# A change to a kernel

A Trainium2 kernel in raw Bass. Each change is traced through the code before it is run; then its result is given, and at the end why.

## The inputs

The reference program's inputs, by name, type and shape:

~~~text
L0_attn_x: float32 [8, 512, 128]
L0_attn_mask: int32 [4, 256]
L0_attn_Wq: float32 [128, 128]
L0_attn_bq: float32 [128]
L0_attn_Wk: float32 [128, 128]
L0_attn_bk: float32 [128]
L0_attn_Wv: float32 [128, 128]
L0_attn_bv: float32 [128]
L0_attn_Wo: float32 [128, 128]
L0_attn_bo: float32 [128]
L0_ffn_sim_matrix: float32 [128, 16]
L0_ffn_gates: float32 [16]
L0_ffn_q_proj: float32 [16, 128, 64]
L0_ffn_k_proj: float32 [16, 128, 64]
L0_ffn_v_proj: float32 [16, 128, 64]
L0_ffn_o_proj: float32 [16, 64, 128]
~~~

## The kernel

This version passes the check below. Parts that the changes do not touch are left out, as marked.

~~~python
from contextlib import ExitStack
import concourse.bass as bass
from concourse import mybir
F32 = mybir.dt.float32
F16 = mybir.dt.float16
BF16 = mybir.dt.bfloat16
ALU = mybir.AluOpType
ACT = mybir.ActivationFunctionType
AX = mybir.AxisListType
P = 128
BIG = 1.0e30
LN_EPS = 1e-5
NORM_EPS = 1e-12
DEN_EPS = 1e-6
def due(count):
    return not isinstance(count, int) or count > 0
class Chain:
    def __init__(self, engine, semaphore, per_pass, index):
        self.engine, self.semaphore, self.n = engine, semaphore, 0
        self.per_pass, self.index = per_pass, index
    def step(self, instruction):
        self.n += 1
        instruction.then_inc(self.semaphore, 1)
        self.engine.wait_ge(self.semaphore, self.index * self.per_pass + self.n)
    def end(self):
        assert self.n == self.per_pass, self.n
def build(nc, x_in, wq_in, bq_in, wk_in, bk_in, wv_in, bv_in, wo_in, bo_in,
          sim_in, gates_in, eq_in, ek_in, ev_in, eo_in, out):
    B, T, D = x_in.shape
    E, _, HD = eq_in.shape
    NT = T // P
    C = 32
    CT = P // C
    NC = T // C
    H, M = 16, 8
    G = 4
    S4 = H // G
    M1 = M + 1
    VW = H * M1
    W3 = 3 * HD
    PAIRS = E // 2
    YN = NT * PAIRS
# ... lines 43 to 48 left out
    with ctx:
        def sb(name, shape, dt=F32):
            return ctx.enter_context(nc.sbuf_tensor(name, shape, dt))
        def sem(name):
            return ctx.enter_context(nc.semaphore(name))
        ident = sb("ident", [P, P])
        ident_bf = sb("ident_bf", [P, P], BF16)
        ones = sb("ones", [P, P])
        future_bf = sb("future_bf", [P, P], BF16)
        past = sb("past", [P, C])
        place_mask = sb("place_mask", [P, S4])
        block_mask = sb("block_mask", [P, VW])
        pair_sel = sb("pair_sel", [P, PAIRS, 2, HD], BF16)
        rank = sb("rank", [P, E])
        half = sb("half", [P, NT])
        neg_half = sb("neg_half", [P, NT])
        half16 = sb("half16", [P, E])
        stage = sb("stage", [P, E, W3])
        w3_hi = sb("w3_hi", [P, E, W3], F16)
        w3_lo = sb("w3_lo", [P, E, W3], F16)
        lin_w = sb("lin_w", [P, 3, D])
        lin_hi = sb("lin_hi", [P, 3, D], F16)
        lin_lo = sb("lin_lo", [P, 3, D], F16)
        wv_raw = sb("wv_raw", [P, D])
        bv_raw = sb("bv_raw", [P, D])
        bv_row = sb("bv_row", [P, D])
        bo_row = sb("bo_row", [P, D])
        bqk = sb("bqk", [P, 2])
        wo = sb("wo", [P, D])
        eo = sb("eo", [P, PAIRS, D])
        sim = sb("sim", [P, E])
        sim_sq = sb("sim_sq", [P, E])
        sim_r = sb("sim_r", [P, 4, E])
        sim_hi = sb("sim_hi", [P, E], F16)
        sim_lo = sb("sim_lo", [P, E], F16)
        gates = sb("gates", [P, E])
        sig = sb("sig", [P, 3, E])
        sigmoid = sb("sigmoid", [P, E])
# ... lines 87 to 93 left out
        xn = sb("xn", [P, NT, D])
        xt_hi = sb("xt_hi", [P, T], F16)
# ... lines 96 to 102 stand in the diff
        acc_v = sb("acc_v", [P, NT, 2, W3])
        acc_s = sb("acc_s", [P, NT, 2, W3])
        y_tmp = sb("y_tmp", [P, TMP, 2, W3])
        y_sum = sb("y_sum", [P, NT, 2, W3])
        qk = sb("qk", [P, NT, 2 * HD])
        v_dup = sb("v_dup", [P, NT, 2, HD])
# ... lines 109 to 112 left out
        q_groups = sb("q_groups", [P, NC, G, C])
        k_places = sb("k_places", [P, NC, S4, C])
        k_chunks = sb("k_chunks", [P, CT, NT, D])
        v_ones = sb("v_ones", [P, NT, S4, G, M1])
        v_blocks = sb("v_blocks", [P, NC, S4, G, M1])
        scores = sb("scores", [P, NT, CT * G * C])
        d_state = sb("d_state", [P, NC - 1, VW])
        state = sb("state", [P, NC, VW])
# ... lines 121 to 124 left out
        k_zero = sb("k_zero", [P, T])
# ... lines 126 to 132 left out
        rwo = sb("rwo", [P, 2, NT, E])
        rwo_parts = sb("rwo_parts", [P, NT, P], BF16)
# ... lines 135 to 138 left out
        out_sb = sb("out_sb", [P, NT, D])
        y_ps = [ctx.enter_context(nc.psum_tensor(f"y_ps{n}", [P, 2, 256], F32)) for n in range(2)]
# ... lines 141 to 153 stand in the diff
        x_loaded = sem("x_loaded")
# ... lines 155 to 165 left out
        gate_step = sem("gate_step")
        gate_arg_ready = sem("gate_arg_ready")
        gate_exp_ready = sem("gate_exp_ready")
        rw_ready = sem("rw_ready")
        y_ready = [sem("y_ready_v"), sem("y_ready_s")]
        y_added_v = sem("y_added_v")
# ... lines 172 to 214 left out
        xr_loaded = sem("xr_loaded")
# ... lines 216 to 222 stand in the diff
                body(1, True, True)
# ... lines 224 to 231 left out
        block = ctx.enter_context(nc.Block())
# ... lines 233 to 253 stand in the diff
                    sp.dma_start(x[:, :, :], x_of(b + 1)).then_inc(x_loaded, 16)
                if attn:
                    if due(b - 1):
                        sp.wait_ge(res_ready, b - 1)
                    sp.dma_start(x_res[:, :, :], x_of(b - 1)).then_inc(xr_loaded, 16)
                if due(b * NT):
                    sp.wait_ge(la_ready, b * NT)
                sp.wait_ge(v_ready, b + 1)
                for s in range(S4):
                    for j in range(CT):
                        sp.dma_start(v_blocks[C * s:C * s + C, j:NC:CT, s, :, :],
                                     v_ones[C * j:C * j + C, :, s, :, :]).then_inc(v_spread, 16)
                if attn:
                    if due(b):
                        sp.wait_ge(out_ready, b)
                    sp.dma_start(out_of(b - 1), out_sb[:, :, :]).then_inc(out_stored, 16)
            passes(body)(sp)
            sp.wait_ge(res_ready, B - 1)
            sp.dma_start(x_res[:, :, :], x_of(B - 1)).then_inc(xr_loaded, 16)
            sp.wait_ge(out_ready, B)
            sp.dma_start(out_of(B - 1), out_sb[:, :, :]).then_inc(out_stored, 16)
            sp.wait_ge(out_stored, 16 * B)
# ... lines 276 to 320 stand in the diff
                    pool.wait_ge(xn_ready, n * NT)
                g.tensor_tensor(rstd[:, :], var_eps[:, :], neg_half[:, :], ALU.pow).then_inc(rstd_ready, 1)
                pool.wait_ge(norm_sq_ready, n + 1)
                g.tensor_tensor(nrm[:, 2, :], nrm[:, 1, :], half[:, :], ALU.pow).then_inc(norm_ready, 1)
            def residual(a):
# ... lines 326 to 332 stand in the diff
            ADDS = 3
            def y_add(b, first, last):
                for n in range(first, last):
                    i, p = n // PAIRS, n % PAIRS
                    if p % 2 == 0 or p == 1:
                        continue
                    count = i * ADDS + (p - 3) // 2
                    pool.wait_ge(y_scaled_s, (b * NT * (PAIRS // 2) + i * (PAIRS // 2) + p // 2 + 1) * 2)
                    if due(b * NT * ADDS + count):
                        pool.wait_ge(y_added_s, b * NT * ADDS + count)
                    g.tensor_tensor(acc_s[:, i, :, :], acc_s[:, i, :, :],
                                    y_tmp[:, count % TMP, :, :], ALU.add).then_inc(y_added_s, 1)
# ... lines 345 to 362 left out
            def state_add(b, first, last):
                for c in range(first, last):
                    pool.wait_ge(d_masked, b * ND + c // DB + 1)
                    if c == 0:
                        if due(b * NT):
                            pool.wait_ge(la_ready, b * NT)
                    else:
                        if due(b * (NC - 1) + c):
                            pool.wait_ge(state_ready, b * (NC - 1) + c)
# ... lines 372 to 404 stand in the diff
                    act.wait_ge(y_ready[0], n * YN // 2)
                if due(n * YN // 2):
                    act.wait_ge(y_ready[1], n * YN // 2)
                if due(n):
                    act.wait_ge(logits_ready, n)
# ... lines 410 to 416 stand in the diff
                    if p % 2 == 0:
                        continue
                    act.wait_ge(rw_ready, b + 1)
                    act.wait_ge(y_ready[1], b * YN // 2 + n // 2 + 1)
# ... lines 421 to 427 left out
                    for u in range(2):
                        dst = acc_s[:, i, u, :] if p == 1 else y_tmp[:, count % TMP, u, :]
                        a_.activation(dst, y_view[1][:, u * W3:(u + 1) * W3], ACT.Copy,
                                      scale=rw[:, i, 2 * p + u:2 * p + u + 1]).then_inc(y_scaled_s, 1)
            def elu_pieces(b):
                for n in range(2):
# ... lines 434 to 436 left out
                    a_.activation(elu_e[:, n, :], g_ps[2 + n][:, :], ACT.Exp, bias=bqk[:, n:n + 1])\
                      .then_inc(elu_parts, 1)
                    a_.activation(elu_r[:, n, :], g_ps[2 + n][:, :], ACT.Relu, bias=bqk[:, n:n + 1])\
                      .then_inc(elu_parts, 1)
            def group_q(b):
# ... lines 442 to 448 stand in the diff
                                  q_t[rows, :].rearrange("p (c t) -> p c t", t=C), ACT.Copy)\
                      .then_inc(q_groups_ready, 1)
            def chunk_k(b):
# ... lines 452 to 454 left out
                for j in range(CT):
                    rows = slice(C * j, C * j + C)
# ... lines 457 to 480 left out
            def attn_out(a):
                act.wait_ge(attn_ready, a + 1)
                if due(a):
                    act.wait_ge(mixed_ready, a * PAIRS)
                a_.activation(attn_t[:, :], g_ps[0][:, :], ACT.Copy).then_inc(attn_t_ready, 1)
                act.wait_ge(rwo_tr_ready, a + 1)
                if due(a):
                    act.wait_ge(rwb_ready, a * PAIRS)
                a_.activation(rwo_t[:, :], g_ps[1].bitcast(BF16)[:, 0:T], ACT.Copy)\
                  .then_inc(rwo_t_ready, 1)
            def val_out(b):
                act.wait_ge(val_tr_ready, b + 1)
                if due(b):
# ... lines 494 to 500 stand in the diff
                y_scale(b, 0, 2)
                elu_pieces(b)
                y_scale(b, 2, 4)
                group_q(b)
                y_scale(b, 4, 6)
                if attn:
                    soft_exp(b - 1, 0)
                    soft_exp(b - 1, 1)
                y_scale(b, 6, 8)
# ... lines 510 to 530 stand in the diff
            passes(body)(act)
# ... lines 532 to 537 left out
            attn_out(a)
# ... lines 539 to 567 stand in the diff
                    last = v.bn_stats(stats[:, i, :], x[:, i, :])
                st.step(last)
                v.memset(wait_pad[:, :], 0.0)
                for i in range(NT):
# ... lines 572 to 577 stand in the diff
                v.tensor_scalar(nrm[:, 1, :], nrm[:, 4, :], float(D), None, ALU.mult)\
# ... lines 579 to 581 left out
                for i in range(NT):
                    v.tensor_scalar(xn[:, i, :], x[:, i, :], mv[:, i, 0:1], rstd[:, i:i + 1],
                                    ALU.subtract, ALU.mult).then_inc(xn_ready, 1)
                dve.wait_ge(norm_ready, n + 1)
                st.step(v.tensor_scalar(nrm[:, 0, :], nrm[:, 2, :], NORM_EPS, None, ALU.max))
                st.step(v.reciprocal(nrm[:, 3, :], nrm[:, 0, :]))
                st.end()
            STATS = 6
            def xt_low(n):
# ... lines 591 to 644 stand in the diff
                for n in range(first, last):
                    i, p = n // PAIRS, n % PAIRS
                    if p % 2:
                        continue
                    dve.wait_ge(y_ready[0], b * YN // 2 + n // 2 + 1)
# ... lines 650 to 696 left out
            def mask_scores(b, i):
                dve.wait_ge(score_ready, b * NT + i + 1)
                if due((b - 1) * NT + i + 1):
                    dve.wait_ge(la_ready, (b - 1) * NT + i + 1)
                v.tensor_tensor(scores[:, i, :].rearrange("p (a q) -> p a q", q=C),
                                g_ps[3 + i % 2][:, :].rearrange("p (a q) -> p a q", q=C),
                                past[:, :].unsqueeze(1).broadcast_to([P, CT * G, C]), ALU.mult)\
                 .then_inc(score_masked, 1)
# ... lines 705 to 728 left out
            def row_max(a, i):
                dve.wait_ge(s_ready, a * NT + i + 1)
                if due(a * NT):
                    dve.wait_ge(neg_max_ready, a * NT)
                v.tensor_reduce(smax[:, i:i + 1], g_ps[i % 2][:, 0:(i + 1) * P], AX.X, ALU.max)\
                 .then_inc(max_ready, 1)
                dve.wait_ge(max_ready, a * NT + i + 1)
                if due(a * NT):
                    dve.wait_ge(probs_ready, a * NT)
                v.tensor_scalar(neg_max[:, i:i + 1], smax[:, i:i + 1], -SCALE, None, ALU.mult)\
                 .then_inc(neg_max_ready, 1)
            def output_weights(a):
# ... lines 741 to 753 left out
            def mix(a, first, last):
                for p in range(first, last):
                    dve.wait_ge(rwb_ready, a * PAIRS + p + 1)
                    dve.wait_ge(attn_t_ready, a + 1)
                    if due(a * PAIRS + max(p - 1, 0)):
                        dve.wait_ge(pair_added, a * PAIRS + max(p - 1, 0))
                    v.tensor_tensor(mixed[:, p % 2, :], g_ps[p % 2][:, :], attn_t[:, :], ALU.mult)\
                     .then_inc(mixed_ready, 1)
            def finish(a):
                dve.wait_ge(pair_added, (a + 1) * PAIRS)
                dve.wait_ge(res_ready, a + 1)
                if due(a * 16):
# ... lines 766 to 780 stand in the diff
                elu(b)
                place_k(b)
                y_add(b, 4, 6)
                if attn:
# ... lines 785 to 827 stand in the diff
            a = B - 1
            v.tensor_copy(rw_prev[:, :, :], rw[:, :, :]).then_inc(rw_ready, 1)
            dve.wait_ge(rw_ready, B + 1)
            k_out(a)
            for i in range(NT):
                row_max(a, i)
            output_weights(a)
# ... lines 835 to 837 left out
        def _(pe):
            t_ = nc.tensor
            def product(dst, lhs, rhs, done=None, start=True):
                (lh, ll), (rh, rl) = lhs, rhs
                t_.matmul(dst, lh, rh, start=start, stop=False)
                t_.matmul(dst, lh, rl, start=False, stop=False)
# ... lines 844 to 849 stand in the diff
                return t[:, i * P:(i + 1) * P]
            def xn_transpose(n):
# ... lines 852 to 854 left out
                for i in range(NT):
                    last = t_.transpose(tile(g_ps[4], i), xn[:, i, :], ident[:, :])
                last.then_inc(xt_ready, 1)
            def gate_logits(n):
                pe.wait_ge(xt_lo_ready, n + 1)
                if due(n):
                    pe.wait_ge(val_t_ready, n)
                for i in range(NT):
                    product(g_ps[2][:, i * E:(i + 1) * E], (tile(xt_hi, i), tile(xt_lo, i)),
                            (sim_hi[:, :], sim_lo[:, :]), logits_ready if i == NT - 1 else None)
            def y_pairs(b, first, last):
# ... lines 866 to 877 left out
            def projections(b):
                pe.wait_ge(logits_read, b + 1)
                for n in range(2):
                    if n == 1:
                        if due(b * 2):
                            pe.wait_ge(val_ready, b * 2)
                    product(g_ps[2 + n][:, :], (lin_hi[:, n, :], lin_lo[:, n, :]),
                            (xt_hi[:, :], xt_lo[:, :]), proj_ready)
                pe.wait_ge(xt_lo_ready, b + 1)
                for i in range(NT):
                    product(tile(g_ps[4], i), (tile(xt_hi, i), tile(xt_lo, i)),
                            (lin_hi[:, 2, :], lin_lo[:, 2, :]), proj_ready if i == NT - 1 else None)
# ... lines 890 to 961 left out
            def qk_transpose(a):
                pe.wait_ge(qkv_ready, (a + 1) * NT * 2)
                if due(a * PAIRS):
                    pe.wait_ge(mixed_ready, a * PAIRS)
                for i in range(NT):
                    t_.transpose(tile(g_ps[0], i), qk[:, i, :], ident[:, :])
                    last = t_.transpose(g_ps[1][0:HD, i * P:(i + 1) * P], qk[:, i, HD:2 * HD], ident[:, :])
                last.then_inc(qk_tr_ready, 1)
            def soft_scores(a, i):
# ... lines 971 to 991 left out
            def attend(a):
# ... lines 993 to 1012 left out
            def add_pair(a, p):
                pe.wait_ge(mixed_ready, a * PAIRS + p + 1)
# ... lines 1015 to 1019 left out
            def output_pairs(a, first, last):
                for p in range(first, last):
                    if p == 0:
                        spread_weights(a, 0)
# ... lines 1024 to 1086 stand in the diff
            qk_transpose(a)
            soft_scores(a, 0)
            soft_scores(a, 1)
            soft_scores(a, 2)
            soft_scores(a, 3)
# ... lines 1092 to 1098 left out
def kernel(**inputs):
# ... lines 1100 to 1108 left out
        args.append(nc.dram_tensor(name, a.shape, _mybir.dt.from_np(a.dtype), kind="ExternalInput").ap())
    shape = inputs["L0_attn_x"].shape
# ... lines 1111 to 1114 left out
~~~

## The check

Each version is built for the chip and then run in the instruction-level simulator with its race detector on. The run must end, and the outputs must be finite and agree with the reference within bounds. A version can fail by a data race, a semaphore race, a deadlock, NaN or inf, wrong values, a read of memory that it has not written, or a refusal by the build. The simulator fills memory that was never written with NaN and refuses most reads of bytes that still belong to an earlier tile.

## Change 1, to the kernel above

~~~diff
--- before.py
+++ after.py
@@ -96,7 +96,7 @@
         xt_lo = sb("xt_lo", [P, T], F16)
         logit = sb("logit", [P, 2, NT, E])
         gmax = sb("gmax", [P, 8, NT])
-        gate = sb("gate", [P, 12, NT, E])
+        gate_sb = sb("gate_sb", [P, 11, NT, E])
         gexp = sb("gexp", [P, NT, E])
         rw = sb("rw", [P, NT, E])
         rw_prev = sb("rw_prev", [P, NT, E])
@@ -141,13 +141,20 @@
         out_ps = ctx.enter_context(nc.psum_tensor("out_ps", [P, NT, D], F32))
         g_ps = [ctx.enter_context(nc.psum_tensor(f"g_ps{n}", [P, 512], F32)) for n in range(5)]
         y_view = [t[:, :, :].rearrange("p a b -> p (a b)")[:, 0:2 * W3] for t in y_ps]
-        w_loaded = sem("w_loaded")
+        gate_loaded = sem("gate_loaded")
+        experts_loaded = sem("experts_loaded")
+        lin_loaded = sem("lin_loaded")
+        out_w_loaded = sem("out_w_loaded")
+        filled = sem("filled")
+        ident_ready = sem("ident_ready")
         const_step = sem("const_step")
         const_ready = sem("const_ready")
         dve_const_step = sem("dve_const_step")
-        dve_const_ready = sem("dve_const_ready")
-        act_const_ready = sem("act_const_ready")
+        w3_hi_ready = sem("w3_hi_ready")
         sim_norm = sem("sim_norm")
+        sim_ready = sem("sim_ready")
+        lin_ready = sem("lin_ready")
+        w3_ready = sem("w3_ready")
         sim_norm_read = sem("sim_norm_read")
         sim_root = sem("sim_root")
         gates_exp = sem("gates_exp")
@@ -216,7 +223,6 @@
         res_ready = sem("res_ready")
         out_ready = sem("out_ready")
         out_stored = sem("out_stored")
-        WEIGHTS = 11 + 3
         def passes(body):
             def run(engine):
                 body(0, False, True)
@@ -233,21 +239,15 @@
         @block.sync
         def _(sp):
             sp.dma_start(x[:, :, :], x_of(0)).then_inc(x_loaded, 16)
-            sp.dma_start(sim[:, :], sim_in).then_inc(w_loaded, 16)
-            sp.dma_start(gates[:, :], gates_in.partition_broadcast(P)).then_inc(w_loaded, 16)
-            sp.dma_start(lin_w[:, 0, :], wq_in).then_inc(w_loaded, 16)
-            sp.dma_start(lin_w[:, 1, :], wk_in).then_inc(w_loaded, 16)
-            sp.dma_start(wv_raw[:, :], wv_in).then_inc(w_loaded, 16)
-            sp.dma_start(bqk[:, 0:1], bq_in.rearrange("(p a) -> p a", a=1)).then_inc(w_loaded, 16)
-            sp.dma_start(bqk[:, 1:2], bk_in.rearrange("(p a) -> p a", a=1)).then_inc(w_loaded, 16)
-            sp.dma_start(bv_raw[:, :], bv_in.partition_broadcast(P)).then_inc(w_loaded, 16)
-            sp.dma_start(bo_row[:, :], bo_in.partition_broadcast(P)).then_inc(w_loaded, 16)
-            sp.dma_start(wo[:, :], wo_in).then_inc(w_loaded, 16)
+            sp.dma_start(sim[:, :], sim_in).then_inc(gate_loaded, 16)
+            sp.dma_start(gates[:, :], gates_in.partition_broadcast(P)).then_inc(gate_loaded, 16)
             for n, w in enumerate((eq_in, ek_in, ev_in)):
                 sp.dma_start(stage[:, :, n * HD:(n + 1) * HD],
-                             w.rearrange("e c d -> c e d")).then_inc(w_loaded, 16)
+                             w.rearrange("e c d -> c e d")).then_inc(experts_loaded, 16)
             sp.dma_start(eo[:, :, :], eo_in.rearrange("(p u) d c -> (u d) p c", u=2))\
-              .then_inc(w_loaded, 16)
+              .then_inc(out_w_loaded, 16)
+            sp.dma_start(wo[:, :], wo_in).then_inc(out_w_loaded, 16)
+            sp.dma_start(bo_row[:, :], bo_in.partition_broadcast(P)).then_inc(out_w_loaded, 16)
             def body(b, attn, norm):
                 if norm:
                     sp.wait_ge(xn_ready, (b + 1) * NT)
@@ -276,45 +276,15 @@
         @block.gpsimd
         def _(pool):
             g = nc.gpsimd
-            consts = Chain(pool, const_step, 40, 0)
-            for t in (ident, future_bf, pair_sel, q_groups, k_chunks, v_blocks, state,
-                      k_zero, rwo_parts):
-                consts.step(g.memset(t[tuple(slice(None) for _ in t.shape)], 0.0))
-            for t in (ones, past, place_mask, block_mask, v_ones):
-                consts.step(g.memset(t[tuple(slice(None) for _ in t.shape)], 1.0))
-            consts.step(g.memset(half[:, :], 0.5))
-            consts.step(g.memset(half16[:, :], 0.5))
-            consts.step(g.memset(neg_half[:, :], -0.5))
-            for e in range(E):
-                last = g.memset(rank[:, e:e + 1], float(E - e))
-            consts.step(last)
-            consts.step(g.affine_select(out=ident[:, :], in_=ident[:, :], compare_op=ALU.not_equal,
-                                        fill=1.0, base=0, pattern=[[-1, P]], channel_multiplier=1))
-            consts.step(g.tensor_copy(ident_bf[:, :], ident[:, :]))
-            consts.step(g.affine_select(out=future_bf[:, :], in_=future_bf[:, :], compare_op=ALU.is_ge,
-                                        fill=-BIG, base=0, pattern=[[-1, P]], channel_multiplier=1))
-            for s in range(S4):
-                rows = slice(C * s, C * s + C)
-                consts.step(g.affine_select(out=past[rows, :], in_=past[rows, :], compare_op=ALU.is_ge,
-                                            fill=0.0, base=0, pattern=[[1, C]], channel_multiplier=-1))
-                consts.step(g.affine_select(out=place_mask[rows, :], in_=place_mask[rows, :],
-                                            compare_op=ALU.is_ge, fill=0.0, base=0,
-                                            pattern=[[-M, S4]], channel_multiplier=1))
-                consts.step(g.affine_select(out=place_mask[rows, :], in_=place_mask[rows, :],
-                                            compare_op=ALU.is_ge, fill=0.0, base=M - 1,
-                                            pattern=[[M, S4]], channel_multiplier=-1))
-            view = block_mask[:, :].rearrange("p (s g m) -> p s g m", s=S4, g=G)
-            consts.step(g.affine_select(out=view, in_=view, compare_op=ALU.is_ge, fill=0.0, base=0,
-                                        pattern=[[-M, S4], [-M * S4, G], [0, M1]], channel_multiplier=1))
-            consts.step(g.affine_select(out=view, in_=view, compare_op=ALU.is_ge, fill=0.0, base=M - 1,
-                                        pattern=[[M, S4], [M * S4, G], [0, M1]], channel_multiplier=-1))
-            for part in range(3):
-                consts.step(g.affine_select(out=pair_sel[:, :, :, :], in_=pair_sel[:, :, :, :],
-                                            compare_op=ALU.not_equal, fill=1.0, base=-E * part,
-                                            pattern=[[-2, PAIRS], [-1, 2], [0, HD]], channel_multiplier=1))
-            g.memset(y_sum[:, 0, 0, 0:1], 0.0).then_inc(const_ready, 1)
-            pool.wait_ge(sim_norm_read, 1)
-            g.tensor_tensor(sim_r[:, 1, :], sim_r[:, 0, :], half16[:, :], ALU.pow).then_inc(sim_root, 1)
+            g.memset(ident[:, :], 0.0).then_inc(filled, 1)
+            g.memset(ones[:, :], 1.0)
+            g.memset(half[:, :], 0.5)
+            g.memset(half16[:, :], 0.5)
+            g.memset(neg_half[:, :], -0.5).then_inc(filled, 1)
+            pool.wait_ge(filled, 2)
+            g.affine_select(out=ident[:, :], in_=ident[:, :], compare_op=ALU.not_equal,
+                            fill=1.0, base=0, pattern=[[-1, P]], channel_multiplier=1)\
+             .then_inc(ident_ready, 1)
             def norm_powers(n):
                 pool.wait_ge(var_ready, n + 1)
                 if due(n * NT):
@@ -326,7 +296,7 @@
                 pool.wait_ge(xr_loaded, (a + 1) * 16)
                 if due(a):
                     pool.wait_ge(out_ready, a)
-                pool.wait_ge(w_loaded, 16 * WEIGHTS)
+                pool.wait_ge(out_w_loaded, 16 * 3)
                 g.tensor_tensor(res[:, :, :], x_res[:, :, :],
                                 bo_row[:, :].unsqueeze(1).broadcast_to([P, NT, D]), ALU.add)\
                  .then_inc(res_ready, 1)
@@ -372,33 +342,79 @@
                     g.tensor_tensor(state[:, c + 1, :], state[:, c, :], d_state[:, c, :], ALU.add)\
                      .then_inc(state_ready, 1)
             norm_powers(0)
+            pool.wait_ge(sim_norm_read, 1)
+            g.tensor_tensor(sim_r[:, 1, :], sim_r[:, 0, :], half16[:, :], ALU.pow).then_inc(sim_root, 1)
+            for e in range(E):
+                g.memset(rank[:, e:e + 1], float(E - e))
+            for t in (past, place_mask, block_mask):
+                g.memset(t[:, :], 1.0)
+            g.memset(v_ones[:, :, :, :, :], 1.0)
+            g.memset(pair_sel[:, :, :, :], 0.0)
+            g.memset(q_groups[:, :, :, :], 0.0)
+            g.memset(state[:, 0, :], 0.0)
+            g.memset(future_bf[:, :], 0.0).then_inc(filled, 1)
+            pool.wait_ge(filled, 3)
+            pool.wait_ge(ident_ready, 1)
+            consts = Chain(pool, const_step, 19, 0)
+            consts.step(g.tensor_copy(ident_bf[:, :], ident[:, :]))
+            consts.step(g.affine_select(out=future_bf[:, :], in_=future_bf[:, :], compare_op=ALU.is_ge,
+                                        fill=-BIG, base=0, pattern=[[-1, P]], channel_multiplier=1))
+            for s in range(S4):
+                rows = slice(C * s, C * s + C)
+                consts.step(g.affine_select(out=past[rows, :], in_=past[rows, :], compare_op=ALU.is_ge,
+                                            fill=0.0, base=0, pattern=[[1, C]], channel_multiplier=-1))
+            view = block_mask[:, :].rearrange("p (s g m) -> p s g m", s=S4, g=G)
+            for side, base in ((1, 0), (-1, M - 1)):
+                for s in range(S4):
+                    rows = slice(C * s, C * s + C)
+                    consts.step(g.affine_select(out=place_mask[rows, :], in_=place_mask[rows, :],
+                                                compare_op=ALU.is_ge, fill=0.0, base=base,
+                                                pattern=[[-side * M, S4]], channel_multiplier=side))
+                consts.step(g.affine_select(out=view, in_=view, compare_op=ALU.is_ge, fill=0.0, base=base,
+                                            pattern=[[-side * M, S4], [-side * M * S4, G], [0, M1]],
+                                            channel_multiplier=side))
+            for part in range(3):
+                consts.step(g.affine_select(out=pair_sel[:, :, :, :], in_=pair_sel[:, :, :, :],
+                                            compare_op=ALU.not_equal, fill=1.0, base=-E * part,
+                                            pattern=[[-2, PAIRS], [-1, 2], [0, HD]],
+                                            channel_multiplier=1))
+            consts.end()
+            g.memset(y_sum[:, 0, 0, 0:1], 0.0).then_inc(const_ready, 1)
             def body(b, attn, norm):
                 if attn:
                     residual(b - 1)
                 y_add(b, 0, 12)
-                state_add(b, 0, 6)
-                y_add(b, 12, 14)
-                state_add(b, 6, 12)
-                y_add(b, 14, 18)
-                state_add(b, 12, 15)
+                state_add(b, 0, 3)
+                y_add(b, 12, 16)
+                state_add(b, 3, 6)
                 if norm:
                     norm_powers(b + 1)
-                y_add(b, 18, 24)
+                state_add(b, 6, 9)
+                y_add(b, 16, 20)
+                state_add(b, 9, 12)
+                y_add(b, 20, 22)
+                state_add(b, 12, 15)
+                y_add(b, 22, 24)
                 y_finish(b, 0)
-                y_add(b, 24, 26)
+                y_add(b, 24, 28)
                 y_finish(b, 1)
-                y_add(b, 26, 28)
+                y_add(b, 28, 30)
                 y_finish(b, 2)
-                y_add(b, 28, 32)
+                y_add(b, 30, 32)
                 y_finish(b, 3)
             passes(body)(pool)
             residual(B - 1)
         @block.scalar
         def _(act):
             a_ = nc.scalar
-            act.wait_ge(w_loaded, 16 * WEIGHTS)
+            act.dma_start(lin_w[:, 0, :], wq_in).then_inc(lin_loaded, 16)
+            act.dma_start(lin_w[:, 1, :], wk_in).then_inc(lin_loaded, 16)
+            act.dma_start(wv_raw[:, :], wv_in).then_inc(lin_loaded, 16)
+            act.dma_start(bqk[:, 0:1], bq_in.rearrange("(p a) -> p a", a=1)).then_inc(lin_loaded, 16)
+            act.dma_start(bqk[:, 1:2], bk_in.rearrange("(p a) -> p a", a=1)).then_inc(lin_loaded, 16)
+            act.dma_start(bv_raw[:, :], bv_in.partition_broadcast(P)).then_inc(lin_loaded, 16)
+            act.wait_ge(gate_loaded, 16 * 2)
             a_.activation(sig[:, 0, :], gates[:, :], ACT.Exp, scale=-1.0).then_inc(gates_exp, 1)
-            a_.activation(w3_hi[:, :, :], stage[:, :, :], ACT.Copy).then_inc(act_const_ready, 1)
             def xt_high(n):
                 act.wait_ge(xt_ready, n + 1)
                 if due(n * YN // 2):
@@ -410,7 +426,7 @@
                 a_.activation(xt_hi[:, :], g_ps[4][:, :], ACT.Copy).then_inc(xt_hi_ready, 1)
             def gate_exp(n):
                 act.wait_ge(gate_arg_ready, n + 1)
-                a_.activation(gexp[:, :, :], gate[:, 10, :, :], ACT.Exp).then_inc(gate_exp_ready, 1)
+                a_.activation(gexp[:, :, :], gate_sb[:, 10, :, :], ACT.Exp).then_inc(gate_exp_ready, 1)
             def y_scale(b, first, last):
                 for n in range(first, last):
                     i, p = n // PAIRS, n % PAIRS
@@ -442,7 +458,6 @@
                 act.wait_ge(q_ready, b + 1)
                 if due(b * NT):
                     act.wait_ge(score_ready, b * NT)
-                act.wait_ge(const_ready, 1)
                 for g in range(G):
                     rows = slice(C * g, C * g + C)
                     a_.activation(q_groups[rows, :, g, :],
@@ -494,7 +509,11 @@
                     act.wait_ge(wo_added, b)
                 a_.activation(val_t[:, :], g_ps[2][:, :], ACT.Copy).then_inc(val_t_ready, 1)
             xt_high(0)
+            act.wait_ge(experts_loaded, 16 * 3)
+            a_.activation(w3_hi[:, :, :], stage[:, :, :], ACT.Copy).then_inc(w3_hi_ready, 1)
             gate_exp(0)
+            act.wait_ge(lin_loaded, 16 * 6)
+            act.wait_ge(const_ready, 1)
             def body(b, attn, norm):
                 if attn:
                     qk_out(b - 1)
@@ -510,21 +529,23 @@
                 chunk_k(b)
                 if attn:
                     soft_exp(b - 1, 2)
+                y_scale(b, 8, 10)
+                if attn:
                     soft_exp(b - 1, 3)
-                y_scale(b, 8, 10)
+                y_scale(b, 10, 12)
                 if attn:
                     probs_out(b - 1, 0)
                     probs_out(b - 1, 1)
-                y_scale(b, 10, 12)
+                y_scale(b, 12, 16)
                 if attn:
                     probs_out(b - 1, 2)
                     probs_out(b - 1, 3)
-                y_scale(b, 12, 16)
+                y_scale(b, 16, 18)
                 if attn:
                     attn_out(b - 1)
-                y_scale(b, 16, 28)
+                y_scale(b, 18, 30)
                 val_out(b)
-                y_scale(b, 28, 32)
+                y_scale(b, 30, 32)
                 if norm:
                     xt_high(b + 1)
                     gate_exp(b + 1)
@@ -539,29 +560,7 @@
         @block.vector
         def _(dve):
             v = nc.vector
-            dve.wait_ge(w_loaded, 16 * WEIGHTS)
-            dve.wait_ge(const_ready, 1)
-            consts = Chain(dve, dve_const_step, 17, 0)
-            consts.step(v.tensor_tensor(sim_sq[:, :], sim[:, :], sim[:, :], ALU.mult))
-            dve.wait_ge(sim_norm, 1)
-            v.tensor_copy(sim_r[:, 0, :], g_ps[0][:, 0:E]).then_inc(sim_norm_read, 1)
-            dve.wait_ge(sim_root, 1)
-            consts.step(v.tensor_scalar(sim_r[:, 2, :], sim_r[:, 1, :], NORM_EPS, None, ALU.max))
-            consts.step(v.reciprocal(sim_r[:, 3, :], sim_r[:, 2, :]))
-            consts.step(v.tensor_tensor(sim_r[:, 0, :], sim[:, :], sim_r[:, 3, :], ALU.mult))
-            consts.step(v.tensor_copy(sim_hi[:, :], sim_r[:, 0, :]))
-            consts.step(v.tensor_tensor(sim_lo[:, :], sim_r[:, 0, :], sim_hi[:, :], ALU.subtract))
-            dve.wait_ge(gates_exp, 1)
-            consts.step(v.tensor_scalar(sig[:, 1, :], sig[:, 0, :], 1.0, None, ALU.add))
-            consts.step(v.reciprocal(sigmoid[:, :], sig[:, 1, :]))
-            by_place = "p (g s m) -> p s g m"
-            consts.step(v.tensor_copy(lin_w[:, 2, :].rearrange("p (s g m) -> p s g m", g=G, m=M),
-                                      wv_raw[:, :].rearrange(by_place, g=G, m=M)))
-            consts.step(v.tensor_copy(bv_row[:, :].rearrange("p (s g m) -> p s g m", g=G, m=M),
-                                      bv_raw[:, :].rearrange(by_place, g=G, m=M)))
-            consts.step(v.tensor_copy(lin_hi[:, :, :], lin_w[:, :, :]))
-            consts.step(v.tensor_tensor(lin_lo[:, :, :], lin_w[:, :, :], lin_hi[:, :, :], ALU.subtract))
-            def statistics(n):
+            def variance(n):
                 st = Chain(dve, stats_step, STATS, n)
                 dve.wait_ge(x_loaded, (n + 1) * 16)
                 for i in range(NT):
@@ -572,6 +571,8 @@
                     last = v.bn_aggr(mv[:, i, :], stats[:, i, :])
                 st.step(last)
                 v.tensor_scalar(var_eps[:, :], mv[:, :, 1], LN_EPS, None, ALU.add).then_inc(var_ready, 1)
+                return st
+            def normalise(n, st):
                 dve.wait_ge(rstd_ready, n + 1)
                 st.step(v.tensor_tensor(nrm[:, 0, :], mv[:, :, 1], rstd[:, :], ALU.mult))
                 st.step(v.tensor_tensor(nrm[:, 4, :], nrm[:, 0, :], rstd[:, :], ALU.mult))
@@ -591,54 +592,60 @@
                 dve.wait_ge(xt_hi_ready, n + 1)
                 v.tensor_tensor(xt_lo[:, :], g_ps[4][:, :], xt_hi[:, :], ALU.subtract)\
                  .then_inc(xt_lo_ready, 1)
-            GATES = 24
+            GATES = 19
             def over_e(t):
                 return t.unsqueeze(2).broadcast_to([P, NT, E])
             def over_i(t):
                 return t.unsqueeze(1).broadcast_to([P, NT, E])
-            def gate_mask(n):
+            top, top_relu, top_rank, second, second_rank, idle, total, inv = \
+                (gmax[:, k, :] for k in range(8))
+            logits = logit[:, 1, :, :]
+            below, ranked, first, rest, below2, ranked2, both, fallback, active, weight = \
+                (gate_sb[:, k, :, :] for k in range(10))
+            def gate_logits(n):
                 st = Chain(dve, gate_step, GATES, n)
                 dve.wait_ge(logits_ready, n + 1)
-                l, l2 = logit[:, 1, :, :], gate[:, 3, :, :]
                 v.tensor_tensor(logit[:, 0, :, :], g_ps[2][:, 0:NT * E].rearrange("p (i e) -> p i e", e=E),
                                 over_e(nrm[:, 3, :]), ALU.mult).then_inc(logits_read, 1)
                 dve.wait_ge(logits_read, n + 1)
-                st.step(v.tensor_tensor(l, logit[:, 0, :, :], over_i(sigmoid[:, :]), ALU.subtract))
-                st.step(v.tensor_reduce(gmax[:, 0, :], l, AX.X, ALU.max))
-                st.step(v.tensor_scalar(gmax[:, 1, :], gmax[:, 0, :], 0.0, None, ALU.max))
-                st.step(v.tensor_scalar(gate[:, 9, :, :], l, 0.0, None, ALU.max))
-                v.tensor_tensor(gate[:, 10, :, :], gate[:, 9, :, :], over_e(gmax[:, 1, :]), ALU.subtract)\
-                 .then_inc(gate_arg_ready, 1)
-                st.step(v.tensor_tensor(gate[:, 0, :, :], l, over_e(gmax[:, 0, :]), ALU.is_ge))
-                st.step(v.tensor_tensor(gate[:, 1, :, :], gate[:, 0, :, :], over_i(rank[:, :]), ALU.mult))
-                st.step(v.tensor_reduce(gmax[:, 2, :], gate[:, 1, :, :], AX.X, ALU.max))
-                st.step(v.tensor_tensor(gate[:, 2, :, :], gate[:, 1, :, :], over_e(gmax[:, 2, :]), ALU.is_ge))
-                st.step(v.tensor_scalar(gate[:, 11, :, :], gate[:, 2, :, :], -BIG, None, ALU.mult))
-                st.step(v.tensor_tensor(l2, gate[:, 11, :, :], l, ALU.add))
-                st.step(v.tensor_reduce(gmax[:, 3, :], l2, AX.X, ALU.max))
-                st.step(v.tensor_tensor(gate[:, 4, :, :], l2, over_e(gmax[:, 3, :]), ALU.is_ge))
-                st.step(v.tensor_tensor(gate[:, 5, :, :], gate[:, 4, :, :], over_i(rank[:, :]), ALU.mult))
-                st.step(v.tensor_reduce(gmax[:, 4, :], gate[:, 5, :, :], AX.X, ALU.max))
-                st.step(v.tensor_tensor(gate[:, 6, :, :], gate[:, 5, :, :], over_e(gmax[:, 4, :]), ALU.is_ge))
-                st.step(v.tensor_tensor(gate[:, 7, :, :], gate[:, 2, :, :], gate[:, 6, :, :], ALU.add))
-                st.step(v.tensor_scalar(gmax[:, 5, :], gmax[:, 0, :], 0.0, None, ALU.is_le))
-                st.step(v.tensor_tensor(gate[:, 8, :, :], gate[:, 7, :, :], over_e(gmax[:, 5, :]), ALU.mult))
-                st.step(v.tensor_scalar(gate[:, 0, :, :], l, 0.0, None, ALU.is_gt))
-                st.step(v.tensor_tensor(gate[:, 1, :, :], gate[:, 0, :, :], gate[:, 8, :, :], ALU.add))
+                st.step(v.tensor_tensor(logits, logit[:, 0, :, :], over_i(sigmoid[:, :]), ALU.subtract))
+                st.step(v.tensor_reduce(top, logits, AX.X, ALU.max))
+                st.step(v.tensor_scalar(top_relu, top, 0.0, None, ALU.max))
+                v.scalar_tensor_tensor(out=gate_sb[:, 10, :, :], in0=logits, scalar=0.0, in1=over_e(top_relu),
+                                       op0=ALU.max, op1=ALU.subtract).then_inc(gate_arg_ready, 1)
                 return st
-            def gate_weights(n, st):
+            def gate_first(st):
+                st.step(v.tensor_tensor(below, logits, over_e(top), ALU.subtract))
+                st.step(v.scalar_tensor_tensor(out=ranked, in0=below, scalar=0.0, in1=over_i(rank[:, :]),
+                                               op0=ALU.is_ge, op1=ALU.mult))
+                st.step(v.tensor_reduce(top_rank, ranked, AX.X, ALU.max))
+                st.step(v.tensor_tensor(first, ranked, over_e(top_rank), ALU.is_ge))
+            def gate_second(st):
+                st.step(v.scalar_tensor_tensor(out=rest, in0=first, scalar=-BIG, in1=logits,
+                                               op0=ALU.mult, op1=ALU.add))
+                st.step(v.tensor_reduce(second, rest, AX.X, ALU.max))
+                st.step(v.tensor_tensor(below2, rest, over_e(second), ALU.subtract))
+                st.step(v.scalar_tensor_tensor(out=ranked2, in0=below2, scalar=0.0, in1=over_i(rank[:, :]),
+                                               op0=ALU.is_ge, op1=ALU.mult))
+            def gate_weights(n):
+                st = Chain(dve, gate_step, GATES, n)
+                st.n = 11
+                st.step(v.tensor_reduce(second_rank, ranked2, AX.X, ALU.max))
+                st.step(v.tensor_tensor(both, ranked2, over_e(second_rank), ALU.is_ge))
+                v.tensor_scalar(idle, top, 0.0, None, ALU.is_le)
+                st.step(v.tensor_tensor(both, both, first, ALU.add))
+                st.step(v.tensor_tensor(fallback, both, over_e(idle), ALU.mult))
+                st.step(v.scalar_tensor_tensor(out=active, in0=logits, scalar=0.0, in1=fallback,
+                                               op0=ALU.is_gt, op1=ALU.add))
                 dve.wait_ge(gate_exp_ready, n + 1)
-                st.step(v.tensor_tensor(gate[:, 2, :, :], gexp[:, :, :], gate[:, 1, :, :], ALU.mult))
-                st.step(v.tensor_reduce(gmax[:, 6, :], gate[:, 2, :, :], AX.X, ALU.add))
-                st.step(v.reciprocal(gmax[:, 7, :], gmax[:, 6, :]))
-                if due(n * YN):
+                st.step(v.tensor_tensor(weight, gexp[:, :, :], active, ALU.mult))
+                st.step(v.tensor_reduce(total, weight, AX.X, ALU.add))
+                if due(n):
+                    v.tensor_copy(rw_prev[:, :, :], rw[:, :, :])
+                st.step(v.reciprocal(inv, total))
+                if due(n):
                     dve.wait_ge(y_scaled_s, n * YN)
-                if due(n * YN):
-                    dve.wait_ge(y_added_v, n * YN)
-                st.step(v.tensor_copy(rw_prev[:, :, :], rw[:, :, :]) if not isinstance(n, int) or n
-                        else v.memset(rw_prev[:, :, :], 0.0))
-                v.tensor_tensor(rw[:, :, :], gate[:, 2, :, :], over_e(gmax[:, 7, :]), ALU.mult)\
-                 .then_inc(rw_ready, 1)
+                v.tensor_tensor(rw[:, :, :], weight, over_e(inv), ALU.mult).then_inc(rw_ready, 1)
                 dve.wait_ge(rw_ready, n + 1)
                 st.end()
             def y_add(b, first, last):
@@ -766,15 +773,48 @@
                     dve.wait_ge(out_stored, a * 16)
                 v.tensor_tensor(out_sb[:, :, :], out_ps[:, :, :], res[:, :, :], ALU.add)\
                  .then_inc(out_ready, 1)
-            statistics(0)
-            dve.wait_ge(act_const_ready, 1)
-            consts.step(v.tensor_tensor(w3_lo[:, :, :], stage[:, :, :], w3_hi[:, :, :], ALU.subtract))
-            v.memset(rwo[:, 0, 0, 0:1], 0.0).then_inc(dve_const_ready, 1)
+            st = variance(0)
+            dve.wait_ge(gate_loaded, 16 * 2)
+            consts = Chain(dve, dve_const_step, 12, 0)
+            consts.step(v.tensor_tensor(sim_sq[:, :], sim[:, :], sim[:, :], ALU.mult))
+            normalise(0, st)
+            dve.wait_ge(sim_norm, 1)
+            v.tensor_copy(sim_r[:, 0, :], g_ps[0][:, 0:E]).then_inc(sim_norm_read, 1)
+            dve.wait_ge(gates_exp, 1)
+            consts.step(v.tensor_scalar(sig[:, 1, :], sig[:, 0, :], 1.0, None, ALU.add))
+            consts.step(v.reciprocal(sigmoid[:, :], sig[:, 1, :]))
+            dve.wait_ge(sim_root, 1)
+            consts.step(v.tensor_scalar(sim_r[:, 2, :], sim_r[:, 1, :], NORM_EPS, None, ALU.max))
+            consts.step(v.reciprocal(sim_r[:, 3, :], sim_r[:, 2, :]))
+            consts.step(v.tensor_tensor(sim_r[:, 0, :], sim[:, :], sim_r[:, 3, :], ALU.mult))
+            consts.step(v.tensor_copy(sim_hi[:, :], sim_r[:, 0, :]))
+            v.tensor_tensor(sim_lo[:, :], sim_r[:, 0, :], sim_hi[:, :], ALU.subtract).then_inc(sim_ready, 1)
             xt_low(0)
-            gate_weights(0, gate_mask(0))
+            dve.wait_ge(lin_loaded, 16 * 6)
+            by_place = "p (g s m) -> p s g m"
+            consts.step(v.tensor_copy(lin_w[:, 2, :].rearrange("p (s g m) -> p s g m", g=G, m=M),
+                                      wv_raw[:, :].rearrange(by_place, g=G, m=M)))
+            consts.step(v.tensor_copy(bv_row[:, :].rearrange("p (s g m) -> p s g m", g=G, m=M),
+                                      bv_raw[:, :].rearrange(by_place, g=G, m=M)))
+            consts.step(v.tensor_copy(lin_hi[:, :, :], lin_w[:, :, :]))
+            v.tensor_tensor(lin_lo[:, :, :], lin_w[:, :, :], lin_hi[:, :, :], ALU.subtract)\
+             .then_inc(lin_ready, 1)
+            for t in (k_chunks, v_blocks, rwo_parts):
+                v.memset(t[tuple(slice(None) for _ in t.shape)], 0.0)
+            consts.step(v.memset(k_zero[HD:P, :], 0.0))
+            dve.wait_ge(const_ready, 1)
+            gate = gate_logits(0)
+            gate_first(gate)
+            gate_second(gate)
+            dve.wait_ge(w3_hi_ready, 1)
+            v.tensor_tensor(w3_lo[:, :, :], stage[:, :, :], w3_hi[:, :, :], ALU.subtract)\
+             .then_inc(w3_ready, 1)
+            consts.step(v.memset(wait_pad[:, :], 0.0))
+            consts.end()
             def body(b, attn, norm):
                 if attn:
                     k_out(b - 1)
+                gate_weights(b)
                 y_add(b, 0, 2)
                 values(b)
                 y_add(b, 2, 4)
@@ -785,43 +825,62 @@
                     row_max(b - 1, 0)
                     row_max(b - 1, 1)
                 y_add(b, 6, 8)
+                if attn:
+                    row_max(b - 1, 2)
                 mask_scores(b, 0)
+                y_add(b, 8, 10)
+                if attn:
+                    row_max(b - 1, 3)
                 mask_scores(b, 1)
-                if attn:
-                    row_max(b - 1, 2)
-                    row_max(b - 1, 3)
-                y_add(b, 8, 10)
-                mask_scores(b, 2)
-                mask_scores(b, 3)
-                if attn:
-                    output_weights(b - 1)
                 y_add(b, 10, 12)
                 mask_states(b, 0)
+                mask_scores(b, 2)
+                y_add(b, 12, 14)
+                mask_scores(b, 3)
+                if norm:
+                    st = variance(b + 1)
+                y_add(b, 14, 16)
                 mask_states(b, 1)
-                y_add(b, 12, 14)
+                if attn:
+                    output_weights(b - 1)
+                y_add(b, 16, 18)
                 mask_states(b, 2)
+                if norm:
+                    normalise(b + 1, st)
+                y_add(b, 18, 20)
                 mask_states(b, 3)
-                y_add(b, 14, 16)
+                if attn:
+                    mix(b - 1, 0, 1)
+                y_add(b, 20, 22)
                 mask_states(b, 4)
-                y_add(b, 16, 20)
-                if norm:
-                    statistics(b + 1)
+                y_add(b, 22, 24)
                 la_values(b, 0)
-                y_add(b, 20, 24)
+                if attn:
+                    mix(b - 1, 1, 2)
+                y_add(b, 24, 28)
+                if attn:
+                    mix(b - 1, 2, 3)
+                y_add(b, 28, 30)
                 la_values(b, 1)
-                y_add(b, 24, 32)
-                if attn:
-                    mix(b - 1, 0, 2)
+                if attn:
+                    mix(b - 1, 3, 4)
+                y_add(b, 30, 32)
+                if attn:
+                    mix(b - 1, 4, 5)
                 if norm:
                     xt_low(b + 1)
                 if attn:
-                    mix(b - 1, 2, 5)
+                    mix(b - 1, 5, 6)
                 if norm:
-                    st = gate_mask(b + 1)
-                if attn:
-                    mix(b - 1, 5, 8)
+                    gate = gate_logits(b + 1)
+                if attn:
+                    mix(b - 1, 6, 7)
                 if norm:
-                    gate_weights(b + 1, st)
+                    gate_first(gate)
+                if attn:
+                    mix(b - 1, 7, 8)
+                if norm:
+                    gate_second(gate)
                 if attn:
                     finish(b - 1)
             passes(body)(dve)
@@ -844,6 +903,7 @@
                 last = t_.matmul(dst, ll, rh, start=False, stop=True)
                 if done is not None:
                     last.then_inc(done, 1)
+            pe.wait_ge(ident_ready, 1)
             pe.wait_ge(dve_const_step, 1)
             t_.matmul(g_ps[0][:, 0:E], ones[:, :], sim_sq[:, :], start=True, stop=True).then_inc(sim_norm, 1)
             def tile(t, i):
@@ -1024,63 +1084,84 @@
                     if p + 1 < PAIRS:
                         spread_weights(a, p + 1)
                     add_pair(a, p)
-            pe.wait_ge(const_ready, 1)
             xn_transpose(0)
+            pe.wait_ge(sim_ready, 1)
             gate_logits(0)
-            pe.wait_ge(dve_const_ready, 1)
+            pe.wait_ge(lin_ready, 1)
             def body(b, attn, norm):
                 if attn:
+                    qk_transpose(b - 1)
+                if isinstance(b, int) and b == 0:
+                    projections(b)
+                    pe.wait_ge(w3_ready, 1)
+                    pe.wait_ge(const_ready, 1)
+                    y_pairs(b, 0, 2)
+                else:
+                    y_pairs(b, 0, 2)
+                    projections(b)
+                y_pairs(b, 2, 4)
+                if attn:
                     start_output(b - 1)
-                    qk_transpose(b - 1)
-                y_pairs(b, 0, 2)
-                projections(b)
-                y_pairs(b, 2, 6)
-                if attn:
                     soft_scores(b - 1, 0)
                     soft_scores(b - 1, 1)
-                y_pairs(b, 6, 8)
+                y_pairs(b, 4, 6)
                 k_to_tokens(b)
                 score(b, 0)
+                if attn:
+                    soft_scores(b - 1, 2)
+                y_pairs(b, 6, 8)
                 score(b, 1)
                 if attn:
-                    soft_scores(b - 1, 2)
                     soft_scores(b - 1, 3)
                 y_pairs(b, 8, 10)
+                chunk_states(b, 0)
                 score(b, 2)
+                y_pairs(b, 10, 12)
                 score(b, 3)
                 if attn:
                     probs_transpose(b - 1, 0)
                     probs_transpose(b - 1, 1)
-                y_pairs(b, 10, 12)
-                chunk_states(b, 0)
+                y_pairs(b, 12, 14)
                 chunk_states(b, 1)
                 if attn:
                     probs_transpose(b - 1, 2)
+                y_pairs(b, 14, 16)
+                chunk_states(b, 2)
+                if attn:
                     probs_transpose(b - 1, 3)
-                y_pairs(b, 12, 14)
-                chunk_states(b, 2)
+                y_pairs(b, 16, 18)
                 chunk_states(b, 3)
-                y_pairs(b, 14, 16)
+                if attn:
+                    attend(b - 1)
+                y_pairs(b, 18, 20)
                 chunk_states(b, 4)
                 if attn:
-                    attend(b - 1)
-                y_pairs(b, 16, 20)
+                    output_pairs(b - 1, 0, 1)
+                y_pairs(b, 20, 22)
                 la_tile(b, 0)
                 la_tile(b, 1)
-                y_pairs(b, 20, 24)
+                y_pairs(b, 22, 24)
+                if attn:
+                    output_pairs(b - 1, 1, 2)
                 la_tile(b, 2)
+                y_pairs(b, 24, 26)
                 la_tile(b, 3)
-                y_pairs(b, 24, 28)
+                y_pairs(b, 26, 28)
+                if attn:
+                    output_pairs(b - 1, 2, 3)
+                y_pairs(b, 28, 30)
                 val_transpose(b)
-                y_pairs(b, 28, 32)
+                if attn:
+                    output_pairs(b - 1, 3, 4)
+                y_pairs(b, 30, 32)
                 if norm:
                     xn_transpose(b + 1)
                 if attn:
-                    output_pairs(b - 1, 0, 3)
+                    output_pairs(b - 1, 4, 6)
                 if norm:
                     gate_logits(b + 1)
                 if attn:
-                    output_pairs(b - 1, 3, PAIRS)
+                    output_pairs(b - 1, 6, PAIRS)
             passes(body)(pe)
             a = B - 1
             start_output(a)
~~~

### Trace

1. Hunks in order.
- Tiles: `gate` [P,12,..] becomes `gate_sb` [P,11,..].
- Semaphores: `w_loaded` splits into `gate_loaded`, `experts_loaded`, `lin_loaded`, `out_w_loaded`. `filled`, `ident_ready`, `w3_hi_ready`, `sim_ready`, `lin_ready`, `w3_ready` arrive; `dve_const_ready` and `act_const_ready` go. `WEIGHTS` goes.
- SP: the weight loads are regrouped.
- Pool: constants are split around `norm_powers(0)`; `residual` waits `out_w_loaded`; the body is reordered.
- ACT: it issues six loads; `w3_hi` moves; the body is reordered.
- DVE: `statistics` becomes `variance` and `normalise`; the gate is fused into 19 steps; `gate_weights` moves to the next body; memsets of `k_chunks`, `v_blocks`, `rwo_parts`, `k_zero` arrive; the body is reordered.
- PE: new waits, `start_output` later, pairs interleaved (`g_ps` banks 0 to 4, `out_ps`).

2. Chain counts. Pool `consts` 19: `ident_bf` 1, `future_bf` 2, `past` 6, two sides of 4+1 give 16, `pair_sel` 19. DVE `consts` 12: `sim_sq` 1, `sig` 2, `sigmoid` 3, four `sim_r`/`sim_hi` steps to 7, `lin_w`, `bv_row`, `lin_hi` to 10, `k_zero` 11, `wait_pad` 12. `GATES` 19: logits 3, first 7, second 11; `st.n = 11` resumes, and eight steps end at 19. Six statistics steps stay. Every `end()` holds.

3. Does startup stall? DVE takes `var_ready` to 1; Pool returns `rstd_ready`, waits `norm_sq_ready`, then gives `norm_ready`. PE needs `ident_ready` 1 and `dve_const_step` 1, the latter from `sim_sq`, which precedes `normalise`. `sim_norm`, `sim_norm_read`, `sim_root` follow. ACT needs only `gate_loaded` 32 for `gates_exp`. DVE's wait on `const_ready` needs Pool after `sim_root`, already past. `gate_exp(0)` follows `w3_hi`, and DVE's `gate_logits(0)` does not wait for it. No cycle.

4. Constants. `half16`, `ones` and `half` carry no increment, but Pool issues them before `neg_half`, whose increment makes `filled` 2. The Trainium skill calls each Pool core strict FIFO and each instruction's completion a join of all cores, so a core's earlier memset shares precede its share of the last one. ACT and DVE wait `const_ready` before touching `q_groups`, `rank`, `v_ones`; PE waits it in body 0 before `y_pairs`. `state[:, 0, :]` is zeroed, and `state_add` writes `c + 1`. `k_chunks` is zeroed on DVE before its body; `chunk_k`'s own wait is left out, so its path from DVE's memset cannot be read.

5. Gate. Is `rw` overwritten under a reader? `y_scaled_s >= n * YN` covers ACT: 16 odd pairs times 2 is 32 per batch. DVE's own reads come earlier, and the waits of its `st.step` calls before the new `rw` cover them. `rw_prev` is copied before the `inv` step, whose wait precedes the new `rw`. At n = 0 no copy occurs, and in the body `output_weights` runs only under `attn`. `gexp` is rewritten only after `gate_arg_ready` b+2, raised by DVE after `gate_weights(b)`. `below >= 0` selects the same entries as `logits >= top`. `gate_sb[:, 10]` is the last of 11. Closed by these lines.

6. Body order, middle trip with `attn`. PE's `soft_scores(2)` needs the `g_ps[0]` maximum and exponential: DVE does `row_max(0)` before `y_add(6, 8)`, and ACT does `soft_exp(0)` after `y_scale(4, 6)`; PE pairs 4 and 5 precede. `output_pairs(0, 1)` needs `mix(0)`, which DVE reaches after `y_add(18, 20)`, and PE has issued pairs 18 and 19. `output_pairs(4, 6)` needs `mix(5)`, after `xt_low(b + 1)`; PE's `xn_transpose` comes first. Pool's `norm_powers` needs `variance`, after `mask_scores(b, 3)`, whose score PE has issued. No printed cycle. The bank of `chunk_states` is left out, so its new place before `score(b, 2)` cannot be fully checked.

7. Split load counts. `gate_loaded` 2 DMAs, wait 32. `experts_loaded` 3, wait 48, before `w3_hi`; DVE inherits it through `w3_hi_ready`, PE through `w3_ready`. `lin_loaded` 6, wait 96 on ACT (before `bqk` is read) and DVE (before `lin_w[:, 2, :]`). `out_w_loaded` 3: `eo`, `wo`, `bo_row`.

8. Who waits for `out_w_loaded`? The name is new, so no unchanged line can hold it, and the diff holds one wait: `pool.wait_ge(out_w_loaded, 16 * 3)` in `residual`. That closes `bo_row`, which Pool itself reads. `wo` and `eo` are operands of the output product. Before the change, DVE waited `w_loaded` for all 14 loads, and PE waited `dve_const_ready` behind it; that edge is gone.

9. Is `eo` still reached? In body 1, Pool runs `residual(0)` first, then `norm_powers(2)`, which raises `rstd_ready`. DVE's `normalise(2, st)` waits for that before `mix(0, 0, 1)`, and PE's `add_pair(0, 0)` waits `mixed_ready`. So PE's pair products come after `out_w_loaded` through `body(1, True, True)`. `eo` closes by this chain.

10. Is `wo` reached? `start_output(0)` runs in body 1 after `y_pairs(1, 2, 4)`, long before any `mix`. Its lines are left out; the names `wo_added` and `val_out`'s wait `act.wait_ge(wo_added, b)` before rewriting `val_t` indicate that it forms `val_t` times `wo`. What PE has waited for in body 1 by then: `qkv_ready`, the y banks freed by DVE `y_add(1, 0, 2)` and ACT `y_scale(1, 0, 2)`, `logits_read` 2, `val_ready` 2 and `xt_lo_ready` 2. DVE there has done `k_out(0)` and `gate_weights(1)`; ACT has written pair 1 to `acc_s`, which needs at most Pool's `y_finish(0, ..)`, earlier than `residual(0)`. None passes Pool's wait.

11. Can SP close it? SP issues `wo` first and later `x_of(1)` and the `v_blocks` copies, whose completion others observe. The Trainium skill's DMA page says completion is not FIFO per issuing engine and that placing two DMAs on one queue is no substitute for a semaphore wait. So this trace takes no order for `wo` from a later load's count. Pool's `residual(0)` could even be held by `xr_loaded` while PE is already at `start_output(0)`. The suspicion of step 8 stands for `wo`: a DMA write and a PE read with nothing between them. In time the load is normally long finished, so values would look right; the missing order is what a race detector reports.

12. Weighing. Counts, gate arithmetic and printed queue orders hold. The one fault found is `wo`, read by PE in `start_output(0)` without an edge from `out_w_loaded`. Doubt remains because that function's body is left out, and because the detector's treatment of one DMA queue is not shown. No deadlock or NaN path was found ahead of it. The forecast is a data race on `wo`.

Verdict before the run: it fails with a data race (chance of passing: 36 in 100).

### Result

The version passed the check.

## Why change 1 passed

A near version failed with a data race:

~~~text
RaceCondition: Serialization hazard (Pool instruction with Q7 core 2 reading SBUF partitions 32-47 then Pool instruction with Q7 core 0 reading SBUF partitions 32-47): the earlier instruction is Pool instruction #40 and engine Pool is only synchronized with Pool instructions through #38 when the current instruction issues; two Q7 cores both reading, or both writing, the same 16 SBUF partitions at the same time can corrupt data and hang the Pool engine (seen on trn2 hardware). Make the Pool engine wait for the earlier instruction's completion before it issues the current one.
Earlier instruction:
[cut]
~~~

From that version to this one:

~~~diff
--- before.py
+++ after.py
@@ -356,29 +356,28 @@
             pool.wait_ge(filled, 3)
             pool.wait_ge(ident_ready, 1)
-            g.tensor_copy(ident_bf[:, :], ident[:, :])
-            g.affine_select(out=future_bf[:, :], in_=future_bf[:, :], compare_op=ALU.is_ge,
-                            fill=-BIG, base=0, pattern=[[-1, P]], channel_multiplier=1)
+            consts = Chain(pool, const_step, 19, 0)
+            consts.step(g.tensor_copy(ident_bf[:, :], ident[:, :]))
+            consts.step(g.affine_select(out=future_bf[:, :], in_=future_bf[:, :], compare_op=ALU.is_ge,
+                                        fill=-BIG, base=0, pattern=[[-1, P]], channel_multiplier=1))
             for s in range(S4):
                 rows = slice(C * s, C * s + C)
-                last = g.affine_select(out=past[rows, :], in_=past[rows, :], compare_op=ALU.is_ge,
-                                       fill=0.0, base=0, pattern=[[1, C]], channel_multiplier=-1)
+                consts.step(g.affine_select(out=past[rows, :], in_=past[rows, :], compare_op=ALU.is_ge,
+                                            fill=0.0, base=0, pattern=[[1, C]], channel_multiplier=-1))
             view = block_mask[:, :].rearrange("p (s g m) -> p s g m", s=S4, g=G)
-            for side in (1, -1):
+            for side, base in ((1, 0), (-1, M - 1)):
                 for s in range(S4):
                     rows = slice(C * s, C * s + C)
-                    g.affine_select(out=place_mask[rows, :], in_=place_mask[rows, :],
-                                    compare_op=ALU.is_ge, fill=0.0, base=0 if side > 0 else M - 1,
-                                    pattern=[[-side * M, S4]], channel_multiplier=side)
-                g.affine_select(out=view, in_=view, compare_op=ALU.is_ge, fill=0.0,
-                                base=0 if side > 0 else M - 1,
-                                pattern=[[-side * M, S4], [-side * M * S4, G], [0, M1]],
-                                channel_multiplier=side).then_inc(const_step, 1)
-                pool.wait_ge(const_step, 1 if side > 0 else 2)
+                    consts.step(g.affine_select(out=place_mask[rows, :], in_=place_mask[rows, :],
+                                                compare_op=ALU.is_ge, fill=0.0, base=base,
+                                                pattern=[[-side * M, S4]], channel_multiplier=side))
+                consts.step(g.affine_select(out=view, in_=view, compare_op=ALU.is_ge, fill=0.0, base=base,
+                                            pattern=[[-side * M, S4], [-side * M * S4, G], [0, M1]],
+                                            channel_multiplier=side))
             for part in range(3):
-                g.affine_select(out=pair_sel[:, :, :, :], in_=pair_sel[:, :, :, :],
-                                compare_op=ALU.not_equal, fill=1.0, base=-E * part,
-                                pattern=[[-2, PAIRS], [-1, 2], [0, HD]], channel_multiplier=1)\
-                 .then_inc(const_step, 1)
-                pool.wait_ge(const_step, 3 + part)
+                consts.step(g.affine_select(out=pair_sel[:, :, :, :], in_=pair_sel[:, :, :, :],
+                                            compare_op=ALU.not_equal, fill=1.0, base=-E * part,
+                                            pattern=[[-2, PAIRS], [-1, 2], [0, HD]],
+                                            channel_multiplier=1))
+            consts.end()
             g.memset(y_sum[:, 0, 0, 0:1], 0.0).then_inc(const_ready, 1)
             def body(b, attn, norm):
~~~

The easiest place to break is Pool's constant block. `g.tensor_copy(ident_bf[:, :], ident[:, :])` and the `future_bf` `affine_select` start at partition 0, so partitions 32-47 belong to Q7 core 2. The loop over `past[rows, :]` with `rows = slice(C * s, C * s + C)` starts at partition 32 when `s` is 1, so core 0 handles the same partitions.

The near version issued these instructions with no wait between them. Its message names core 2 and then core 0, both reading 32-47. The earlier instruction is likely one of the two start-0 instructions and the later one likely the `past` slice at 32. The message's cut text does not name the pair.

The deciding rule comes from the message: Pool must wait for the earlier instruction before issuing one in which another core also reads, or also writes, the same 16 partitions. The GPSIMD page adds that consecutive Pool instructions are not a barrier between cores.

This version wraps each in `consts.step(...)`, whose `self.engine.wait_ge(...)` follows every increment. It also covers the opposite change, from a `place_mask` slice to the start-0 `block_mask` view. The 19 steps match `Chain(pool, const_step, 19, 0)`. The removed block in the first kernel stepped its `affine_select` calls in the same way. The memsets before it all start at 0 and are closed by `pool.wait_ge(filled, 3)`.

The trace in hindsight. Steps 11 and 12 went wrong; steps 8 to 10 hold. Step 10 admits of `start_output` "Its lines are left out", yet step 11 concludes "The suspicion of step 8 stands for `wo`". An order was declared missing after step 11 had set aside the later load on SP's queue, `x_of(1)`, whose completion others observe. Step 8 rightly finds just one printed wait on `out_w_loaded`, but that supported an open question, not a race as the forecast. The run reports no race there, and nothing about it was run on a chip.

The real risk was not visited. Step 2 only counted the 19 steps, and step 4 covered memsets and who waits for `const_ready`. Neither asked why each `affine_select` is stepped. The printed `past[rows, :]` and `place_mask[rows, :]` beside full-height operands show the start partition moving between 0, 32, 64 and 96, and `consts.step` shows the wait that makes this safe.

To carry over. When Pool setup is reordered or its waits thinned, compare the start partitions of all Pool instructions with no completion wait between them, and require a completion wait or an explicit drain wherever a different Q7 core also reads, or also writes, the same 16 partitions, even if the tiles differ.
